# A change to a kernel

A Trainium2 kernel in raw Bass for eight cores. Each change is traced through the code before it is run; then its result is given, and at the end why.

## The inputs

From the reference program:

~~~python
kernel_name = 'mk_audio_tower_d1_tok_aud1d768_r4_ddd79c'
~~~

The reference program's inputs, by name, type and shape, before any split over the cores:

~~~text
x: float32 [8, 120000]
L0_tok_conv_w0: float32 [128, 1, 10]
L0_tok_ln_g0: float32 [128]
L0_tok_ln_b0: float32 [128]
L0_tok_conv_w1: float32 [128, 128, 3]
L0_tok_ln_g1: float32 [128]
L0_tok_ln_b1: float32 [128]
L0_tok_conv_w2: float32 [128, 128, 3]
L0_tok_ln_g2: float32 [128]
L0_tok_ln_b2: float32 [128]
L0_tok_conv_w3: float32 [128, 128, 3]
L0_tok_ln_g3: float32 [128]
L0_tok_ln_b3: float32 [128]
L0_tok_conv_w4: float32 [128, 128, 3]
L0_tok_ln_g4: float32 [128]
L0_tok_ln_b4: float32 [128]
L0_tok_conv_w5: float32 [128, 128, 2]
L0_tok_ln_g5: float32 [128]
L0_tok_ln_b5: float32 [128]
L0_tok_conv_w6: float32 [128, 128, 2]
L0_tok_ln_g6: float32 [128]
L0_tok_ln_b6: float32 [128]
L0_tok_fln_g: float32 [128]
L0_tok_fln_b: float32 [128]
L0_tok_proj_w: float32 [128, 192]
L0_tok_proj_b: float32 [192]
L0_attn_w_qkv: float32 [576, 192]
L0_attn_w_proj: float32 [192, 192]
L0_attn_b_proj: float32 [192]
L0_ffn_gate_weight: float32 [8, 192]
L0_ffn_gate_bias: float32 [8]
L0_ffn_w1: float32 [8, 128, 192]
L0_ffn_w2: float32 [8, 192, 128]
L0_ffn_w3: float32 [8, 128, 192]
L0_ffn_sw1: float32 [128, 192]
L0_ffn_sw2: float32 [192, 128]
L0_ffn_sw3: float32 [128, 192]
~~~

## The kernel

This version passes the check below. Parts that the changes do not touch are left out, as marked.

~~~python
# ... lines 1 to 3 stand in the diff
import concourse.bass as bass
from concourse import mybir
f32 = mybir.dt.float32
f16 = mybir.dt.float16
bf16 = mybir.dt.bfloat16
i32 = mybir.dt.int32
ACT = mybir.ActivationFunctionType
ALU = mybir.AluOpType
AX = mybir.AxisListType
CH = 128
BATCH, POS_ALL = 8, 374
CORES = 8
POS = -(-POS_ALL // CORES)
POS_PAD = POS + 1
SAMPLES = 320
X_ALL = 120000
TAPS = [10, 3, 3, 3, 3, 2, 2]
STEP0 = 4096
LAYER_COLS = [STEP0 >> l for l in range(6)]
STEPS = BATCH * POS_PAD * 64 // STEP0
BN = 6
EPS_SUM = CH * 1e-5
ROOT_CH = math.sqrt(CH)
QUAD, HALF = 4, 2
COLS = 512
XROWS = HALF * TAPS[0] * QUAD
SROWS = 3 * TAPS[0] * QUAD
X_LEN = STEP0 * (STEPS + 2) + 8
FRONT_SIZES = {"mask": XROWS, "chunk_sum": 8, "w0": CH, "w0_rows": QUAD * CH, "take_high": 1}
FRONT_COLS = sum(FRONT_SIZES.values())
FRONT_ENDS = np.cumsum(list(FRONT_SIZES.values())).tolist()
FRONT = {name: slice(end - size, end) for (name, size), end in zip(FRONT_SIZES.items(), FRONT_ENDS)}
MAGIC = float(0x5F1FFFF9)
NEWTON1 = (-0.703952253, 0.703952253 * 2.38924456)
NEWTON2 = (-0.5 * (1 + 3.2e-7), 1.5 * (1 + 3.2e-7))
G0, G1, G2, G3 = range(4)
FIRST = {G0: 1, G1: 1, G2: 1, G3: 2}
LAST = {G0: STEPS, G1: STEPS, G2: STEPS, G3: STEPS + 3}
UNITS = [("L0", 6), ("L0", 7), (G2, 0), (G2, 1), ("L0", 0), ("L0", 1), (G0, 0), ("L0", 2), (G0, 1), ("L0", 3),
         (G1, 0), ("L0", 4), (G1, 1), ("L0", 5), (G3, 0), (G3, 1)]
BEHIND = [1] * 4 + [0] * 12
UNIT = {kind: u for u, kind in enumerate(UNITS)}
BANK = [0, 1, 2, 0, 1, 2, 0, 1, 2, 0, 1, 2, 0, 1, 2, 1]
STAGE = [u % 4 for u in range(16)]
VECTOR_CASTS = [[], [UNIT[G2, 1]], [], [], [UNIT[G3, 0]]]
VECTOR_HIGH = [u for place in VECTOR_CASTS for u in place]
TILES = {G0: [(1, t) for t in range(8)], G1: [(1, t) for t in range(8, 16)],
# ... lines 51 to 62 stand in the diff
    return 0 if kind == "L0" else FIRST[kind]
def last_step(kind):
    return STEPS - 1 if kind == "L0" else LAST[kind]
def active(kind, s):
    return first_step(kind) <= s <= last_step(kind)
def layer_active(layer, s):
    return layer not in TAIL_STEPS or TAIL_STEPS[layer][0] <= s <= TAIL_STEPS[layer][1]
def tiles_of(g, s):
    return [(n, layer, t) for n, (layer, t) in enumerate(TILES[g]) if active(g, s) and layer_active(layer, s)]
def half_tiles(g, s, b):
    return [n for n, _, _ in tiles_of(g, s) if n // 4 == b]
def unit_active(u, s):
    kind, b = UNITS[u]
    return active(kind, s) if kind == "L0" else bool(half_tiles(kind, s, b))
def half_order(s):
    return (1, 0) if s > STEPS else (0, 1)
def halves(g):
    return [(s, b) for s in range(FIRST[g], LAST[g] + 1) for b in half_order(s) if half_tiles(g, s, b)]
def half_count(g, s, b):
    return halves(g).index((s, b)) + 1 if (s, b) in halves(g) else step_count(g, s)
def step_count(g, s):
    return sum(x <= s for x, _ in halves(g))
def halo_made(layer, n):
    kind = HALO_UNIT[layer][0]
    return all(active(kind, s) and layer_active(layer, s) for s in (n - 1, n))
def halo_count(layer, n):
    return sum(halo_made(layer, x) for x in range(n + 1))
def in_order(u, s):
    return ORDER.index((u, s)) + 1
def units_at(n):
    units = [u for u in range(16) if unit_active(u, n - BEHIND[u])]
    return units if n <= STEPS else sorted(units, key=lambda u: (UNITS[u] == (G3, 0), u))
# ... lines 95 to 105 left out
def conv_tower(nc, d, keep):
    lasting, gain_s, WH, WL, H5, M, bias, ones, wt, loads, splits = keep
    ident, gains = lasting[:, 0:128], lasting[:, 128:144]
    ctx = ExitStack()
    with ctx:
        def sb(name, shape, dt=f32):
            return ctx.enter_context(nc.sbuf_tensor(name, shape, dt))
        def ps(name, shape):
            return ctx.enter_context(nc.psum_tensor(name, shape, f32))
        def sem(name):
            return ctx.enter_context(nc.semaphore(name))
# ... lines 117 to 130 left out
        gram = sb("gram", [XROWS, XROWS])
        W0P = sb("w0_stacked", [SROWS, QUAD, CH], f16)
# ... lines 133 to 137 left out
        raw = [sb(f"raw_{n}", list(hi.shape)) for n, (_, hi, _) in enumerate(splits)]
        S = sb("windows_stacked", [SROWS, HALF, COLS], f16)
        H = [sb(f"act{l}", [128, 2, LAYER_COLS[l] + 2], f16) for l in range(5)]
# ... lines 141 to 146 left out
        PT1 = sb("proj_turned1", [128, 128])
        PT2 = sb("proj_turned2", [D2, 128])
        PB1 = sb("proj_b_turned1", [128, BROWS])
        PB2 = sb("proj_b_turned2", [D2, BROWS])
# ... lines 151 to 158 stand in the diff
        consts_in = sem("consts_in")
        w1_in = sem("layer_1_w_in")
        w_in = sem("w_in")
        lasting_in = sem("lasting_in")
# ... lines 163 to 172 left out
        join_in = sem("join_weights_in")
        proj_c = sem("proj_centred_done")
        proj_t = sem("proj_turned_done")
        proj_k = sem("proj_turns_kept")
        qkv_made = sem("proj_qkv_made")
        bias_cleared = sem("bias_buffers_cleared")
        bias_rounded = sem("bias_high_done")
        raw_in = sem("raw_in")
        mean_ready = sem("conv_w_mean_ready")
        row_mean = sem("w0_rows_mean_ready")
        first_weights = sem("layer_1_weights_ready")
# ... lines 184 to 190 stand in the diff
        z_ready = sem("z_ready")
        q_ready = sem("q_ready")
        v_ready = sem("v_ready")
        rx_ready = sem("rx_ready")
        r_ready = sem("r_ready")
        xn_done = sem("xn_done")
# ... lines 197 to 204 stand in the diff
        gelu_done = sem("gelu_done")
        high_done = {of: sem(f"high_done_{name}") for of, name in ((True, "vector"), (False, "scalar"))}
        low_done = sem("low_done")
        halo = [sem(f"halo{l}") for l in range(5)]
# ... lines 209 to 211 left out
        def every_target(u):
            kind, k = UNITS[u]
            if kind == "L0":
                return [(0, 1 + COLS * k, 0, COLS)]
            if kind == G0:
                return [(1, 1 + COLS * k, 0, COLS)]
            if kind == G1:
                return [(1, 1 + 1024 + COLS * k, 0, COLS)]
            if kind == G2:
# ... lines 221 to 228 left out
        def high_half(eng, u, n):
            s = n - BEHIND[u]
            eng.wait_ge(gelu_done, in_order(u, s))
            kind, part = UNITS[u]
            reader, at = {"L0": (G0 if part < 4 else G1, s), G0: (G2, s - 1), G1: (G2, s - 1),
                          G2: (G3, s), G3: (G3, s)}[kind]
            if at >= FIRST[reader]:
                half = {G2: 0, G3: 1}.get(kind)
                eng.wait_ge(y_ready[reader], step_count(reader, at) if half is None else half_count(reader, at, half))
# ... lines 238 to 240 left out
            for layer, col, c, cols in unit_target(u, s):
                dst, src = act_cols(layer, 0, col, cols, s), A[STAGE[u]][:, c:c + cols]
# ... lines 243 to 260 left out
        def keep_halo(eng, layer, n, reader, count):
            if not halo_made(layer, n):
                return
            eng.wait_ge(y_ready[reader], count)
            wait_low(eng, UNIT[HALO_UNIT[layer]], n - 1)
            last = LAYER_COLS[layer]
            (nc.vector if n > STEPS else nc.gpsimd).tensor_tensor(
                H[layer][:, :, 0:1], H[layer][:, :, last:last + 1], zeros[:], ALU.add).then_inc(halo[layer], 1)
# ... lines 269 to 277 left out
        def _(sp):
            sp.dma_start(front[:], d["front"]).then_inc(consts_in, 16)
            def load_windows(g):
                for j in range(HALF):
                    for k5 in range(2):
                        p = j * 40 + k5 * 20
                        start = (g + 1) * STEP0 + j * 2048 + k5
                        src = d["x5"][:, start:start + 2048]
                        sp.dma_start(X[p:p + 20, :], src.rearrange("k (q n) -> k q n", q=QUAD)).then_inc(x_in, 16)
            def stack_windows(j, g):
                for part, row in ((0, 0), (0, 80), (1, 40)):
                    if row == 0:
# ... lines 290 to 292 left out
                    sp.dma_start(S[row:row + 40, j, :], XHL[j * 40:j * 40 + 40, part, :]).then_inc(s_in[j], 16)
# ... lines 294 to 300 left out
            def step(n):
                if n <= STEPS:
                    if n >= 1:
                        sp.wait_ge(e_ready, in_order(UNIT["L0", 7], n - 1))
                    stack_windows(1, n - 1)
                if not active("L0", n):
                    return
                sp.wait_ge(e_ready, in_order(UNIT["L0", 3], n))
# ... lines 309 to 316 stand in the diff
                step(n)
                for dst, src, done in later[n * share:(n + 1) * share]:
                    sp.dma_start(dst, src).then_inc(done, 16)
            sp.wait_ge(x_in, 64 * (STEPS + 2))
            for j in range(HALF):
                sp.wait_ge(s_in[j], stacked(j, STEPS - 1))
            sp.wait_ge(later_in, 16 * (len(loads) - JOIN_LOADS))
        @block.tensor
        def _(pe):
            pe.wait_ge(lasting_in, 16)
            pe.wait_ge(w0_centred, 1)
            nc.tensor.transpose(GB[:, 0:TAPS[0]], w0c[:], ident[0:TAPS[0], 0:TAPS[0]]).then_inc(w0_turned, 1)
            pe.wait_ge(w0_expanded, 1)
            nc.tensor.matmul(GB[0:XROWS, 0:XROWS], w0x[:], w0x[:], start=True, stop=True).then_inc(w0_turned, 1)
            pe.wait_ge(w0_expanded, 2)
            def gram_z(g):
# ... lines 333 to 335 left out
                nc.tensor.matmul(GB[0:XROWS, :], gram[:], X[:], start=True, stop=True).then_inc(z_ready, 1)
# ... lines 337 to 342 left out
            def gram_r(g):
                pe.wait_ge(rx_ready, g + 2)
# ... lines 345 to 353 left out
            def conv(g, s, first=0, count=8, begins=None):
# ... lines 355 to 359 left out
                if begins:
                    before, at = {G0: (G3, s - 1), G1: (G2, s - 1), G3: (G0, s), G2: (G1, s)}[g]
                    if step_count(before, at):
                        pe.wait_ge(scaled[before], step_count(before, at))
# ... lines 364 to 367 left out
                for n, layer, t in mine:
                    at = s if g == G2 else s - 1
                    v = {1: UNIT["L0", t // 2], 2: UNIT[(G0, G1)[t // 4 % 2], t // 2 % 2],
                         3: UNIT[G2, t // 2 % 2], 4: UNIT[G3, 0], 5: UNIT[G3, 1]}[layer]
                    if t % 2 == 0:
                        wait_low(pe, v, at)
                    taps = TAPS[layer]
                    w = 3 * (layer - 1)
                    src = H[layer - 1]
# ... lines 377 to 383 left out
                    if n == half_tiles(g, s, n // 4)[-1]:
                        last.then_inc(y_ready[g], 1)
# ... lines 386 to 389 left out
            def turn(g, b, n):
# ... lines 391 to 394 left out
                pe.wait_ge(scaled[g], half_count(g, s, b))
# ... lines 396 to 471 left out
            def turn_projection():
                pe.wait_ge(proj_c, 2)
                pe.wait_ge(xn_done, STEPS + 1)
# ... lines 475 to 478 left out
            def with_qkv(dst, w1, w2, cols):
                nc.tensor.matmul(dst, w1[:], wt["qkv1"][:, cols], start=True, stop=False)
                nc.tensor.matmul(dst, w2[:], wt["qkv2"][:, cols], start=False, stop=True).then_inc(qkv_made, 1)
# ... lines 482 to 484 left out
            n = STEPS + 1
            turn_projection()
            conv(G3, n, 4, 3, begins=True)
            turn(G2, 0, n)
            turn(G2, 1, n)
            pe.wait_ge(proj_k, 4)
            with_qkv(join_q, PT1, PT2, slice(0, D))
            conv(G3, n, 0, 4)
            with_qkv(join_bias_q, PB1, PB2, slice(0, D))
            turn(G3, 1, n)
            with_qkv(join_bias_kv, PB1, PB2, slice(D, 3 * D))
            with_qkv(join_kv, PT1, PT2, slice(D, 3 * D))
            turn(G3, 0, n)
            keep_busy(FILL["layer 3 gelu"])
            n = STEPS + 2
            conv(G3, n, 4, 3, begins=True)
            keep_busy(FILL["layer 4 norm"])
            turn(G3, 1, n)
            keep_busy(FILL["layer 4 gelu"])
            n = STEPS + 3
            conv(G3, n, 4, 3, begins=True)
# ... lines 506 to 522 stand in the diff
            def chained(ins):
                done[0] += 1
                ins.then_inc(setup, 1)
                dve.wait_ge(setup, done[0])
            dve.wait_ge(consts_in, 16)
            chained(nc.vector.reduce_sum(w0sum[:], w0, AX.X))
            chained(nc.vector.tensor_scalar(w0sum[:], w0sum[:], -1.0 / CH, None, ALU.mult))
            nc.vector.tensor_tensor(w0c[:], w0, w0sum[:].to_broadcast([TAPS[0], CH]), ALU.add).then_inc(w0_centred, 1)
            chained(nc.vector.reduce_sum(row_sum[:], w0_rows, AX.X))
            nc.vector.tensor_scalar(row_sum[:], row_sum[:], -1.0 / CH, None, ALU.mult).then_inc(row_mean, 1)
            dve.wait_ge(w0_turned, 1)
            nc.vector.tensor_copy(
                w0x[:].rearrange("p (j k q) -> p j k q", j=HALF, q=QUAD),
                GB[:, 0:TAPS[0]].unsqueeze(1).unsqueeze(3).to_broadcast([128, HALF, TAPS[0], QUAD]),
            ).then_inc(w0_expanded, 1)
            dve.wait_ge(w0_turned, 2)
            nc.vector.tensor_tensor(gram[:], GB[0:XROWS, 0:XROWS], mask, ALU.mult).then_inc(w0_expanded, 1)
# ... lines 540 to 559 stand in the diff
                    dve.wait_ge(e_ready, in_order(UNIT["L0", QUAD - 1], 0))
                for j in range(HALF):
                    if g >= 0 and stacked(j, g - 1):
                        dve.wait_ge(s_in[j], stacked(j, g - 1))
                nc.vector.tensor_tensor(XN[:], GB[0:XROWS, :], X[:], ALU.mult).then_inc(xn_done, 1)
                dve.wait_ge(xn_done, g + 2)
# ... lines 566 to 584 stand in the diff
                    return
                before, at = {G0: (G3, s - 1), G3: (G0, s), G1: (G2, s - 1), G2: (G1, s)}[g]
                v = UNIT[before, b]
# ... lines 588 to 628 stand in the diff
                        high_half(dve, u, n)
            gram_q(-1)
            first = slice(0, TAPS[1])
            rest = slice(TAPS[1], 16)
# ... lines 633 to 639 stand in the diff
            chained(nc.vector.tensor_scalar(Wsum[:, first], Wsum[:, first], -1.0 / CH, None, ALU.mult))
            chained(nc.vector.tensor_tensor(W[:, first, :], W[:, first, :],
                                            Wsum[:, first].unsqueeze(2).to_broadcast([128, TAPS[1], CH]), ALU.add))
            chained(nc.vector.tensor_copy(WH[:, first, :], W[:, first, :]))
# ... lines 644 to 668 stand in the diff
                for w, mean, centred in ((wt["proj"], p_mean, Pc), (wt["proj_b"], pb_mean, pbc)):
                    chained(nc.vector.reduce_sum(mean[:], w[:], AX.X))
                    yield
                    chained(nc.vector.tensor_scalar(mean[:], mean[:], -1.0 / D, None, ALU.mult))
                    yield
                    nc.vector.tensor_tensor(centred[:], w[:], mean[:].to_broadcast(list(w.shape)), ALU.add).then_inc(proj_c, 1)
                    yield
                out_bias, low = slice(3 * D, 5 * D), slice(32, BROWS)
                chained(nc.vector.tensor_copy(bias[:, out_bias], wt["out_bias"][:]))
                yield
                nc.vector.tensor_tensor(bias[low, out_bias], wt["out_bias"][low, :], bias[low, out_bias], ALU.subtract)
# ... lines 680 to 717 stand in the diff
            low = slice(32, BROWS)
# ... lines 719 to 728 stand in the diff
            nc.scalar.activation(probe[:, 1:2], probe[:, 0:1], ACT.Gelu)
            act.wait_ge(row_link, 1)
            nc.scalar.activation(row_high[:], w0_rows, ACT.Copy).then_inc(row_link, 1)
            act.wait_ge(w_centred, 1)
            nc.scalar.activation(WH[:, TAPS[1]:, :], W[:, TAPS[1]:, :], ACT.Copy).then_inc(w_high, 1)
            act.wait_ge(lasting_in, 16)
            nc.scalar.activation(gain_s[:], gains[:, 0:8], ACT.Copy, scale=ROOT_CH).then_inc(gains_ready, 1)
            act.wait_ge(gains_ready, 1)
            act.wait_ge(act_zero, 2)
            def gelu(u, n):
                s = n - BEHIND[u]
                act.wait_ge(e_ready, in_order(u, s))
                prev = previous_user(STAGE, u, n)
                if prev:
                    wait_low(act, prev[0], prev[1])
                for layer, _, c, cols in unit_target(u, s):
# ... lines 745 to 750 stand in the diff
                        gelu(u, n)
# ... lines 752 to 764 stand in the diff
                             (PB1[:, 0:BROWS:32], join_turns[:, 256:257].to_broadcast([128, 2])),
                             (PB2[:, 0:BROWS:32], join_turns[0:D2, 257:258].to_broadcast([D2, 2]))):
# ... lines 767 to 774 stand in the diff
                if n == STEPS + 1:
                    act.wait_ge(qkv_made, 1)
                    nc.scalar.activation(M[:, 0:D], join_q, ACT.Copy)
                    act.wait_ge(qkv_made, 2)
                    nc.scalar.activation(bias[:, 0:D], join_bias_q, ACT.Copy).then_inc(bias_rounded, 1)
                    act.wait_ge(qkv_made, 3)
                    nc.scalar.activation(bias[:, D:3 * D], join_bias_kv, ACT.Copy).then_inc(bias_rounded, 1)
                    act.wait_ge(qkv_made, 4)
                    nc.scalar.activation(M[:, D:3 * D], join_kv, ACT.Copy)
# ... lines 784 to 789 stand in the diff
            for t, value in ((ones, 1.0), (PB1, 0.0), (PB2, 0.0)):
# ... lines 791 to 796 stand in the diff
            pool.wait_ge(row_link, 1)
            pool.wait_ge(row_link, 2)
            third = slice(0, SROWS // 3)
            nc.gpsimd.tensor_tensor(w0_low[:], w0_rows[third], row_high[third], ALU.subtract)\
                .then_inc(row_link, 1)
            pool.wait_ge(row_link, 3)
            nc.gpsimd.tensor_tensor(row_high[:], row_high[:], take_high.unsqueeze(2).to_broadcast([SROWS, QUAD, CH]),
# ... lines 804 to 818 stand in the diff
                        keep_halo(pool, 1, n, G2, step_count(G2, n - 1))
                    if kind == (G3, 0):
                        keep_halo(pool, 2, n, G3, step_count(G3, n))
                        keep_halo(pool, 3, n, G3, step_count(G3, n))
# ... lines 823 to 836 stand in the diff
GPOS = POS_PAD // GROUPS
TOK = BATCH * GPOS
NTOK = GROUPS * TOK
# ... lines 840 to 872 left out
def tokens_part(nc, keep, wt, out, S, link, out_left):
# ... lines 874 to 876 left out
    with ctx:
        def sb(name, shape, dt=f32):
            return ctx.enter_context(nc.sbuf_tensor(name, shape, dt))
# ... lines 880 to 893 left out
        VN = [sb(f"values_normed_halves{k}", [TOK, GROUPS, HEADS, VSLOT], f16) for k in range(2)]
        ident16 = sb("ident_f16", [128, 128], f16)
        Q = sb("queries", [GPOS, GROUPS, HEADS, SLOT])
        raw = sb("values_as_they_come", [TOK, GROUPS, D])
# ... lines 898 to 916 left out
        stats = sb("tstats", [TOK, 2, BN])
# ... lines 918 to 934 left out
        def wait_high(eng, n):
            eng.wait_ge(S["ex"], n + 1)
            eng.wait_ge(S["p_high_a" if n in SCALAR_HIGH else "p_high"], sum((u in SCALAR_HIGH) == (n in SCALAR_HIGH) for u in range(n + 1)))
# ... lines 938 to 951 left out
        def pair(banks, g):
            return B[banks[g // 2]][:, g % 2 * D:g % 2 * D + D]
        @block.tensor
        def _(pe):
# ... lines 956 to 958 left out
            def turn(src, bank, width, sem_):
# ... lines 960 to 988 left out
            for at, banks in ((D, (3, 2)), (0, (0, 1))):
                for g in range(GROUPS):
                    o = pair(banks, g)
                    nc.tensor.matmul(o, z[:, g_cols(g)], M[:, D + at:2 * D + at], start=True, stop=False)
                    nc.tensor.matmul(o, ones[:], bias[:, D + at:2 * D + at], start=False, stop=True).then_inc(S["qkv"], 1)
# ... lines 994 to 1028 left out
            for k in range(2):
                pe.wait_ge(S["mask"], k + 1)
                for made in ("vn", "vn_h") if k == 0 else ("vn_r",):
                    pe.wait_ge(S[made], 1)
# ... lines 1033 to 1060 left out
            def mix(g):
                pe.wait_ge(S["v_split"], 2)
                for done, made in (("p_high", False), ("p_high_a", True)):
                    pe.wait_ge(S[done], sum((u in SCALAR_HIGH) == made for u in range(CHUNK * (g + 1))))
                pe.wait_ge(S["p_low_v"], sum(u not in POOL_LOW for u in range(CHUNK * (g + 1))))
                pe.wait_ge(S["p_low_p"], sum(u in POOL_LOW for u in range(CHUNK * (g + 1))))
# ... lines 1067 to 1089 left out
            def out_proj(g):
                pe.wait_ge(S["ot_s"], 2 * (g + 1))
                nc.tensor.matmul(pair(KEPT, g), XT1[:, g_cols(g)], wt["op1"][:], start=False, stop=False)
                nc.tensor.matmul(pair(KEPT, g), XT2[:, g_cols(g)], wt["op2"][:], start=False, stop=(g != 0)).then_inc(S["op"], 1)
# ... lines 1094 to 1102 left out
            for g in range(GROUPS):
                pe.wait_ge(S["xn"], g + 1)
                for bank, width, cols in zip(NORMED_BANKS[g // 2], (128, D2), (slice(0, 128), slice(128, D))):
                    nc.tensor.transpose(B[bank][0:width, g_cols(g % 2)], xn[:, g, cols], ident).then_inc(S["yt"], 1)
# ... lines 1107 to 1156 left out
        def _(act):
            A = nc.scalar.activation
            act.wait_ge(S["e6"], 1)
            A(h6[:].rearrange("c (g b j) -> c b g j", g=GROUPS, b=BATCH),
              B[2][:, 0:NTOK].rearrange("c (b g j) -> c b g j", g=GROUPS, b=BATCH), ACT.Gelu, scale=gain_s[:, 6:7], bias=gains[:, 14:15]).then_inc(S["h6"], 1)
            for g in range(GROUPS):
                act.wait_ge(S["fl_e"], g + 1)
                A(z[:, g_cols(g)], B[FINAL_BANKS[g]][:, 0:TOK], ACT.Identity, scale=gain_s[:, 7:8], bias=gains[:, 15:16]).then_inc(S["z"], 1)
            act.wait_ge(S["tiny"], 1)
            A(tiny[:, 1:2], tiny[:, 0:1], ACT.Exp)
            for bank, some in ((3, slice(0, 2)), (2, slice(2, 3))):
                act.wait_ge(S["qkv"], some.stop)
                o = B[bank][:, 0:(some.stop - some.start) * D].rearrange("p (g c) -> p g c", c=D)
                A(v2[:, some, :], o, ACT.Square).then_inc(S["square"], 1)
                A(raw[:, some, :], o, ACT.Copy).then_inc(S["v_raw"], 1)
            act.wait_ge(S["r2"], 1)
            act.wait_ge(S["padded"], 3)
            for g in range(GROUPS):
                act.wait_ge(S["qkv"], GROUPS + max(g + 1, 2))
                A(K[:, g, :, 0:HD], pair((0, 1), g).rearrange("p (h d) -> p h d", h=HEADS), ACT.Copy,
                  scale=r2[:, g:g + 1]).then_inc(S["k_s"], 1)
            act.wait_ge(S["qkv"], 3 * GROUPS)
            for g in range(GROUPS):
                A(Q[:, g, :, 0:HD], pair((6, 7), g)[0:GPOS, :].rearrange("p (h d) -> p h d", h=HEADS), ACT.Copy,
                  scale=r2[0:GPOS, g:g + 1]).then_inc(S["q_s"], 1)
            act.wait_ge(S["kt"], 1)
            A(KT[0][:], B[0][:, 0:NTOK], ACT.Copy).then_inc(S["kt_s"], 1)
            act.wait_ge(S["vn_f"], 1)
            A(VN[0][:].rearrange("p g h d -> p (g h) d")[:, :, HD:2 * HD], vn[:], ACT.Copy).then_inc(S["vn_h"], 1)
            for c in range(1, CHUNKS):
                act.wait_ge(S["kt"], c + 1)
                A(KT[c][:], B[c][:, 0:NTOK], ACT.Copy).then_inc(S["kt_s"], 1)
            act.wait_ge(S["qt"], 1)
            for h in range(CHUNK):
                A(QB[:, :, h, :], B[7][:, 0:GROUPS * CHUNKS * GPOS].rearrange("p (n q) -> p n q", q=GPOS), ACT.Copy,
                  scale=wt["slots"][:, h:h + 1]).then_inc(S["qb"], 1)
            for k, p in VT_SCALAR:
                act.wait_ge(S["vt"], 3 * k + p + 1)
                A(VT[k][:, 2 * p:2 * p + 2, :], turned_values(k, p), ACT.Copy).then_inc(S["vt_s"], 1)
            for n in range(len(UNITS_VV)):
# ... lines 1197 to 1201 left out
                if n in SCALAR_HIGH:
                    A(unit_weights(0, n), scores, ACT.Exp, scale=0.25).then_inc(S["p_high_a"], 1)
                A(Pf[n % len(Pf)], scores, ACT.Exp, scale=0.25).then_inc(S["ex"], 1)
                for k, rows in enumerate((128, 64)):
                    if n == QX_AT[k]:
                        act.wait_ge(S["s0in"], k + 1)
                        A(S0[0:rows, k, :], S0[0:rows, k, :], ACT.Exp, scale=0.25).then_inc(S["ex0"], 1)
                if n == QW_AT:
                    for g in range(GROUPS):
                        act.wait_ge(S["p0t"], max(g + 1, 2))
                        A(P[0][:, g, :, 0:GPOS], query_weights_turned(g), ACT.Copy).then_inc(S["p0_high"], 1)
            A(tiny[:, 1:2], tiny[:, 0:1], ACT.Sigmoid)
            for g in range(GROUPS):
                act.wait_ge(S["ot"], 2 * (g + 1))
                A(XT1[:, g_cols(g)], B[MIXED_BANKS[g]][:, 0:TOK], ACT.Copy).then_inc(S["ot_s"], 1)
                A(XT2[:, g_cols(g)], B[MIXED_BANKS[g]][0:D2, TOK:2 * TOK], ACT.Copy).then_inc(S["ot_s"], 1)
            for n, some in enumerate((slice(0, 2), slice(2, 3))):
                cols, wide = slice(some.start * TOK, some.stop * TOK), slice(0, (some.stop - some.start) * TOK)
                act.wait_ge(S["yt"], 2 * some.stop)
                A(YH[:, cols], B[NORMED_BANKS[n][0]][:, wide], ACT.Copy).then_inc(S["yh"], 1)
                A(YS[0:D2, cols], B[NORMED_BANKS[n][1]][0:D2, wide], ACT.Copy).then_inc(S["yh"], 1)
            act.wait_ge(S["xn"], GROUPS)
            for n, some in enumerate((slice(0, 2), slice(2, 3))):
                A(h0[:, some, :], B[KEPT[n]][:, 0:(some.stop - some.start) * D].rearrange("p (g d) -> p g d", d=D), ACT.Copy).then_inc(S["h0"], 1)
# ... lines 1226 to 1233 left out
        def _(dve):
            v = nc.vector
            count = [0]
            def chained(ins):
                count[0] += 1
                ins.then_inc(link, 1)
                dve.wait_ge(link, count[0])
            def rsqrt(source, n, low=None, eps=None, factor=1.0, dst=None, done=None):
                x, y0, xy, a, y1 = (t[:, 0:n] for t in rt)
                y1 = y1 if dst is None else dst
# ... lines 1244 to 1257 left out
            squares = halves[:, :, 2]
# ... lines 1259 to 1266 left out
            v.tensor_tensor(TA[:], B[0][:, 0:NTOK].rearrange("p (g c) -> p g c", g=GROUPS),
                            r[:, 0:GROUPS].unsqueeze(2).to_broadcast([TOK, GROUPS, CH]), ALU.mult).then_inc(S["t6"], 1)
# ... lines 1269 to 1290 left out
            v.tensor_tensor(vn[:], raw[:].rearrange("p g (h d) -> p (g h) d", h=HEADS),
                            r.unsqueeze(2).to_broadcast([TOK, GROUPS * HEADS, HD]), ALU.mult).then_inc(S["vn_f"], 1)
            dve.wait_ge(S["vn_f"], 1)
            first, second = (VN[k][:].rearrange("p g h d -> p (g h) d") for k in range(2))
            high, low = first[:, :, 0:HD], first[:, :, 2 * HD:3 * HD]
            chained(v.tensor_copy(high, vn[:]))
            v.tensor_tensor(low, vn[:], high, ALU.subtract).then_inc(S["vn"], 1)
# ... lines 1298 to 1341 left out
            def normed_low(n, some):
                cols, wide = slice(some.start * TOK, some.stop * TOK), slice(0, (some.stop - some.start) * TOK)
# ... lines 1344 to 1378 left out
            def before(x, k, n, order, pairs):
                shape = [TOK, GROUPS, n, n]
# ... lines 1381 to 1414 left out
        def _(pool):
# ... lines 1416 to 1446 left out
        def _(sp):
# ... lines 1448 to 1451 left out
JOIN_LOADS = 5
WEIGHTS = {
# ... lines 1454 to 1458 left out
def audio_tower(nc, d, out):
    ctx = ExitStack()
    with ctx:
        def sb(name, shape, dt=f32):
            return ctx.enter_context(nc.sbuf_tensor(name, shape, dt))
        S = {n: ctx.enter_context(nc.semaphore("s_" + n)) for n in TOKEN_SIGNALS}
        link = ctx.enter_context(nc.semaphore("token_link"))
# ... lines 1466 to 1468 left out
        WH = sb("conv_w_high", [128, 16, CH], f16)
        WL = sb("conv_w_low", [128, 16, CH], f16)
        M = sb("proj_qkv", [128, 3 * D])
# ... lines 1472 to 1475 left out
        src = {
# ... lines 1477 to 1481 left out
        loads = [(wt[n][:], src[n]) for n in WEIGHTS]
        splits = []
        for n, shape in SPLIT.items():
            for part, rows in (("a", 128), ("b", D2))[:1 if n == "w2" else 2]:
                hi = sb(f"w_{n}{part}_high", [128, *shape], f16)
                lo = sb(f"w_{n}{part}_low", [rows, *shape], f16)
                wt[f"{n}{part}h"], wt[f"{n}{part}l"] = hi, lo
                srcs = [(0, d[n][0:128])] if part == "a" else [(0, d[n][128:D]), (D2, d[n][128:D])]
# ... lines 1490 to 1493 left out
def layout(inputs):
# ... lines 1495 to 1529 left out
    place = np.arange(TOK)[:, None] % GPOS == np.arange(GPOS)[None, :]
    near_v = np.concatenate([place, np.where(place, 0.0, -VV_FAR)], axis=1).astype(np.float32)
    earlier = np.tril(np.ones((EXPERTS, EXPERTS), np.float32), -1).reshape(1, -1)
    made = {
# ... lines 1534 to 1542 left out
    made = {k: np.ascontiguousarray(a) for k, a in made.items()}
# ... lines 1544 to 1558 left out
~~~

## The check

Each version is built for the chip and then run in the instruction-level simulator with its race detector on. The run must end, and the outputs must be finite and agree with the reference within bounds. A version can fail by a data race, a semaphore race, a deadlock, NaN or inf, wrong values, a read of memory that it has not written, or a refusal by the build. The simulator fills memory that was never written with NaN and refuses most reads of bytes that still belong to an earlier tile. The race detector takes semaphore waits and drains, with what follows from them, as order. Queue order serves between TensorE's matmuls and transposes, except in the row-tile case below; on another engine it does not order a compute instruction's write after an earlier compute instruction's read, whatever the distance. It also counts as data races, when nothing orders them, two engines on one PSUM bank and 32-partition quadrant, reads included; two matmuls from different row tiles of one tiling mode into one bank and quadrant; and two Pool instructions in which different Q7 cores both read or both write the same 16 partitions, the cores being counted from each operand's start partition. A wait on an engine's compute instruction covers its earlier compute instructions. Most reads of SBUF or PSUM bytes last written under another tensor's name are refused, padding included.

## Change 1, to the kernel above

~~~diff
--- before.py
+++ after.py
@@ -1,3 +1,4 @@
+import itertools
 import math
 from contextlib import ExitStack
 import numpy as np
@@ -51,12 +52,14 @@
          G2: [(2, t) for t in range(8)],
          G3: [(3, t) for t in range(4)] + [(4, 0), (4, 1), (5, 0)]}
 YPAIR = {G0: 0, G1: 1, G3: 0, G2: 1}
-SPLIT_STEPS = {STEPS + 1: [0, 1, 2, 3, 4], STEPS + 2: [5, 6]}
-JOIN_STEP, JOIN_GROUPS, JOIN_AT = 2, (G0, G1), (2,)
+SPLIT_STEPS = {2: [0, 1, 2], 3: [3], 4: [4], 5: [5], 6: [6]}
+SPLIT_EXPERTS = 3
+SPLIT_BEHIND = [("L0", 7), ("L0", 1), (G0, 1), (G1, 0), ("L0", 5)]
+JOIN_STEP, JOIN_GROUPS = 2, (G0, G1)
 FILL = {"layer 3 gelu": 8, "layer 4 norm": 6, "layer 4 gelu": 6, "layer 5 norm": 6, "layer 5 gelu": 6,
         "layer 6 norm": 10, "layer 6 gelu": 2, "last norm": 12, "experts norm": 8, "experts input": 4}
-GRAM_OPS, GRAM_FROM = 7, 3
-EARLY_OPS = 2
+ROOT_BEFORE = {("L0", 6): (G2, 1), (G2, 0): (G0, 0), (G0, 0): (G1, 0), ("L0", 3): (G3, 0)}
+GRAM_ROOT_BEFORE = ("L0", 5)
 TAIL_STEPS = {3: (2, STEPS + 1), 4: (3, STEPS + 2), 5: (4, STEPS + 3)}
 HALO_UNIT = [("L0", 7), (G1, 1), (G2, 1), (G3, 0), (G3, 1)]
 def first_step(kind):
@@ -151,8 +154,12 @@
         zeros = sb("zeros", [128, 2, 1], f16)
         A = [sb(f"gelu{k}", [128, COLS]) for k in range(4)]
         T = [sb(f"scaled{k}", [128, 8, CH]) for k in range(2)]
-        stats = sb("stats", [128, 4, BN])
-        rs = {k: [sb(f"rsqrt_{k}_{n}", [128, w]) for n in range(5)] for k, w in (("g", 8), ("x", 32))}
+        stats = [sb(f"stats{g}", [128, 4, BN]) for g in range(4)]
+        padded = [sb(f"padded_squares{g}", [128, 8]) for g in range(4)]
+        roots = [sb(f"one_over_root{g}", [128, 8]) for g in range(4)]
+        power = sb("minus_half", [128, 32])
+        gram_squares = sb("window_squares", [128, 32])
+        gram_roots = sb("window_roots", [128, 32])
         Y = [ps(f"Y{k}", [128, 8, CH]) for k in range(2)]
         E = [ps(f"E{k}", [128, COLS]) for k in range(3)]
         GB = ps("gram_bank", [128, COLS])
@@ -184,7 +191,6 @@
         probe_zero = sem("table_probe_zero")
         split_high = sem("split_high_done")
         tail_low = sem("tail_low_done")
-        tail_link = sem("tail_link")
         row_link = sem("w0_rows_link")
         w_centred = sem("conv_w_centred")
         w_high = sem("conv_w_high_done")
@@ -197,8 +203,12 @@
         xhl_done = sem("xhl_done")
         s_in = [sem(f"s_in{j}") for j in range(HALF)]
         xhigh = sem("xhigh_done")
-        gram_link = sem("gram_link")
-        link = {g: sem(f"norm_link{g}") for g in range(4)}
+        gram_summed = sem("gram_summed")
+        gram_rooted = sem("gram_rooted")
+        summed = {g: sem(f"stats_ready{g}") for g in range(4)}
+        rooted = {g: sem(f"root_ready{g}") for g in range(4)}
+        power_set = sem("minus_half_set")
+        eps_added = sem("eps_added")
         y_ready = {g: sem(f"y_ready{g}") for g in range(4)}
         scaled = {g: sem(f"scaled{g}") for g in range(4)}
         e_ready = sem("e_ready")
@@ -309,8 +319,8 @@
                 stack_windows(0, n)
                 sp.wait_ge(xn_done, n + 2)
                 load_windows(n + 1)
-            later = [(dst, src, join_in) for dst, src in loads[:JOIN_LOADS]]
-            later += [(w[row:row + src.shape[0]], src, raw_in) for w, (srcs, _, _) in zip(raw, splits) for row, src in srcs]
+            later = [(w[row:row + src.shape[0]], src, raw_in) for w, (srcs, _, _) in zip(raw, splits) for row, src in srcs]
+            later += [(dst, src, join_in) for dst, src in loads[:JOIN_LOADS]]
             later += [(dst, src, later_in) for dst, src in loads[JOIN_LOADS:]]
             share = -(-len(later) // STEPS)
             for n in range(STEPS + 1):
@@ -506,17 +516,21 @@
             keep_busy(FILL["layer 5 norm"])
             turn(G3, 1, n)
             keep_busy(FILL["layer 5 gelu"])
-        def rsqrt_ops(tiles, source, n, at=0):
-            x, y0, xy, a, y1 = (t[:, at:at + n] for t in tiles)
-            v = nc.vector
-            yield lambda: v.tensor_scalar(x, source, 0.0, EPS_SUM, ALU.max, ALU.add)
-            yield lambda: v.tensor_scalar(y0.bitcast(i32), x.bitcast(i32), -0.5, MAGIC, ALU.mult, ALU.add)
-            yield lambda: v.tensor_tensor(xy, x, y0, ALU.mult)
-            yield lambda: v.scalar_tensor_tensor(a, xy, NEWTON1[0], y0, ALU.mult, ALU.mult)
-            yield lambda: (v.scalar_tensor_tensor(y0, a, NEWTON1[1], y0, ALU.add, ALU.mult),
-                           v.scalar_tensor_tensor(xy, a, NEWTON1[1], xy, ALU.add, ALU.mult))[-1]
-            yield lambda: v.scalar_tensor_tensor(a, xy, NEWTON2[0], y0, ALU.mult, ALU.mult)
-            yield lambda: v.scalar_tensor_tensor(y1, a, NEWTON2[1], y0, ALU.add, ALU.mult)
+        def every_square(g, wide):
+            squares = stats[g][:].rearrange("p a (t x) -> p (a t) x", x=3)[:, :, 2]
+            return squares[:, wide]
+        def root_places(g, s):
+            places = [n for n, _, _ in tiles_of(g, s)]
+            return slice(places[0] // 4 * 4, places[-1] // 4 * 4 + 4)
+        def root_pieces(g, s):
+            whole = s <= STEPS and (g, s) != (G2, STEPS)
+            if whole:
+                return [(root_places(g, s), [b for b in range(2) if half_tiles(g, s, b)])]
+            return [(slice(4 * b, 4 * b + 4), [b]) for b in half_order(s) if half_tiles(g, s, b)]
+        def every_piece(g):
+            return [(s, wide, bs) for s in range(FIRST[g], LAST[g] + 1) for wide, bs in root_pieces(g, s)]
+        def root_count(g, s, b):
+            return [n + 1 for n, (at, _, bs) in enumerate(every_piece(g)) if at == s and b in bs][0]
         @block.vector
         def _(dve):
             done = [0]
@@ -540,20 +554,14 @@
             def gram_q(g):
                 dve.wait_ge(z_ready, g + 2)
                 nc.vector.tensor_tensor(Q[:], GB[0:XROWS, :], X[:], ALU.mult).then_inc(q_ready, 1)
-            def gram_rsqrt_ops(g):
+            def gram_sum(g):
                 dve.wait_ge(v_ready, g + 2)
-                base = GRAM_OPS * (g + 1)
-                for n, op in enumerate(rsqrt_ops(rs["x"], GB[:, 0:32], 32)):
-                    if n:
-                        dve.wait_ge(gram_link, base + n)
-                    yield op().then_inc(gram_link, 1)
-                dve.wait_ge(gram_link, base + GRAM_OPS)
-                r = rs["x"][4][:].rearrange("p (a q) -> p a q", q=QUAD).unsqueeze(2)
+                nc.vector.tensor_scalar(gram_squares[:], GB[:, 0:32], 0.0, EPS_SUM, ALU.max, ALU.add).then_inc(gram_summed, 1)
+            def gram_expand(g):
+                dve.wait_ge(gram_rooted, g + 2)
+                r = gram_roots[:].rearrange("p (a q) -> p a q", q=QUAD).unsqueeze(2)
                 nc.vector.tensor_copy(RX[:].rearrange("p (a k q) -> p a k q", k=TAPS[0], q=QUAD),
                                       r.to_broadcast([128, 4 * HALF, TAPS[0], QUAD])).then_inc(rx_ready, 1)
-            def gram_rsqrt(g):
-                for _ in gram_rsqrt_ops(g):
-                    pass
             def gram_scale(g):
                 dve.wait_ge(r_ready, g + 2)
                 if g == 0:
@@ -566,19 +574,19 @@
                 nc.vector.tensor_copy(XHL[:, 0, :], XN[:]).then_inc(xhigh, 1)
                 dve.wait_ge(xhigh, g + 2)
                 nc.vector.tensor_tensor(XHL[:, 1, :], XN[:], XHL[:, 0, :], ALU.subtract).then_inc(xhl_done, 1)
-            every_square = stats[:].rearrange("p a (t x) -> p (a t) x", x=3)[:, :, 2]
-            norm_links = {g: [0] for g in range(4)}
-            def statistics(g, s, places, links, count):
+            def statistics(g, s, b):
+                places = half_tiles(g, s, b)
+                if not places:
+                    return
+                dve.wait_ge(y_ready[g], half_count(g, s, b))
                 y = Y[YPAIR[g]]
                 for p in sorted({n // 2 for n in places}):
                     if 2 * p + 1 in places:
                         pair = y[:, 2 * p:2 * p + 2, :].rearrange("p t c -> p c t")
                     else:
                         pair = y[:, 2 * p, :].unsqueeze(2).to_broadcast([128, CH, 2])
-                    made = nc.vector.bn_stats(stats[:, p, :], pair)
-                count[0] += 1
-                made.then_inc(links, 1)
-                dve.wait_ge(links, count[0])
+                    made = nc.vector.bn_stats(stats[g][:, p, :], pair)
+                made.then_inc(summed[g], 1)
             def scale(g, s, b):
                 places = half_tiles(g, s, b)
                 if not places:
@@ -588,41 +596,11 @@
                 before = [x for x in ORDER if x[0] == v and x[1] <= at]
                 if before:
                     dve.wait_ge(e_ready, in_order(*before[-1]))
+                dve.wait_ge(rooted[g], root_count(g, s, b))
                 p = slice(places[0], places[-1] + 1)
                 nc.vector.tensor_tensor(T[YPAIR[g]][:, p, :], Y[YPAIR[g]][:, p, :],
-                                        rs["g"][4][:, p].unsqueeze(2).to_broadcast([128, len(places), CH]),
+                                        roots[g][:, p].unsqueeze(2).to_broadcast([128, len(places), CH]),
                                         ALU.mult).then_inc(scaled[g], 1)
-            def first_statistics(g, s):
-                dve.wait_ge(y_ready[g], half_count(g, s, 0))
-                statistics(g, s, half_tiles(g, s, 0), link[g], norm_links[g])
-            def norm(g, s, and_gram=False, begun=False):
-                if not begun and half_tiles(g, s, 0):
-                    first_statistics(g, s)
-                if half_tiles(g, s, 1):
-                    dve.wait_ge(y_ready[g], half_count(g, s, 1))
-                    statistics(g, s, half_tiles(g, s, 1), link[g], norm_links[g])
-                gram = gram_rsqrt_ops(s) if and_gram else iter(())
-                for n, op in enumerate(rsqrt_ops(rs["g"], every_square, 8)):
-                    norm_links[g][0] += 1
-                    op().then_inc(link[g], 1)
-                    if n >= GRAM_FROM:
-                        next(gram, None)
-                    if g in JOIN_GROUPS and s >= JOIN_STEP and n in JOIN_AT:
-                        next(join, None)
-                    dve.wait_ge(link[g], norm_links[g][0])
-                for b in range(2):
-                    scale(g, s, b)
-                    next(gram, None)
-                for _ in gram:
-                    pass
-            def norm_half_ops(g, s, b, links, made):
-                dve.wait_ge(y_ready[g], half_count(g, s, b))
-                statistics(g, s, half_tiles(g, s, b), links, made)
-                for op in rsqrt_ops(rs["g"], every_square[:, 4 * b:4 * b + 4], 4, 4 * b):
-                    made[0] += 1
-                    op().then_inc(links, 1)
-                    yield
-                    dve.wait_ge(links, made[0])
             def cast(place, n):
                 for u in VECTOR_CASTS[place]:
                     if unit_active(u, n - BEHIND[u]):
@@ -633,7 +611,8 @@
             dve.wait_ge(w_in, 16)
             chained(nc.vector.reduce_sum(Wsum[:, rest], W[:, rest, :], AX.X))
             nc.vector.tensor_scalar(Wsum[:, rest], Wsum[:, rest], -1.0 / CH, None, ALU.mult).then_inc(mean_ready, 1)
-            gram_rsqrt(-1)
+            gram_sum(-1)
+            gram_expand(-1)
             gram_scale(-1)
             dve.wait_ge(w1_in, 16)
             chained(nc.vector.reduce_sum(Wsum[:, first], W[:, first, :], AX.X))
@@ -644,25 +623,36 @@
             nc.vector.tensor_tensor(WL[:, first, :], W[:, first, :], WH[:, first, :], ALU.subtract).then_inc(first_weights, 1)
             def step(n):
                 if active(G2, n - 1):
-                    norm(G2, n - 1, begun=True)
+                    statistics(G2, n - 1, 1)
+                    for b in range(2):
+                        scale(G2, n - 1, b)
                 cast(0, n)
-                if active(G0, n):
-                    norm(G0, n)
-                cast(1, n)
-                if active(G1, n):
-                    norm(G1, n)
-                cast(2, n)
+                for place, g in ((1, G0), (2, G1)):
+                    if active(g, n):
+                        for b in range(2):
+                            statistics(g, n, b)
+                        if g in JOIN_GROUPS and n >= JOIN_STEP:
+                            next(join, None)
+                        for b in range(2):
+                            scale(g, n, b)
+                    cast(place, n)
                 if active("L0", n):
                     gram_q(n)
                 if active(G3, n):
-                    norm(G3, n, active("L0", n))
-                elif active("L0", n):
-                    gram_rsqrt(n)
+                    for b in range(2):
+                        statistics(G3, n, b)
+                if active("L0", n):
+                    gram_sum(n)
+                if active(G3, n):
+                    for b in range(2):
+                        scale(G3, n, b)
+                if active("L0", n):
+                    gram_expand(n)
                 cast(3, n)
                 if active("L0", n):
                     gram_scale(n)
                 if active(G2, n) and n < STEPS:
-                    first_statistics(G2, n)
+                    statistics(G2, n, 0)
                 cast(4, n)
             def centre_projection():
                 dve.wait_ge(join_in, 16 * JOIN_LOADS)
@@ -680,38 +670,26 @@
             join = centre_projection()
             for n in range(STEPS + 1):
                 step(n)
-            def finish(u, n, between=iter(())):
+            def finish(u, n):
                 if UNITS[u] == (G3, 0):
                     keep_halo(dve, 3, n, G3, half_count(G3, n, 1))
                 if UNITS[u] == (G3, 1):
                     keep_halo(dve, 4, n, G3, half_count(G3, n, 1))
                 if vector_high(u, n - BEHIND[u]):
                     high_half(dve, u, n)
-                    next(between, None)
                 low_half(dve, u, n)
-                next(between, None)
             n = STEPS + 1
             for _ in join:
                 pass
-            other_links = [0]
-            first = norm_half_ops(G2, n - 1, 0, link[G2], norm_links[G2])
-            second = norm_half_ops(G2, n - 1, 1, tail_link, other_links)
-            for _ in first:
-                next(second)
-            scale(G2, n - 1, 0)
-            for _ in second:
-                pass
-            scale(G2, n - 1, 1)
-            early = norm_half_ops(G3, n, 1, link[G3], norm_links[G3])
-            for _ in range(EARLY_OPS):
-                next(early)
-            finish(UNIT[G2, 0], n, early)
-            finish(UNIT[G2, 1], n, early)
-            for _ in early:
-                pass
+            for b in range(2):
+                statistics(G2, n - 1, b)
+            for b in range(2):
+                scale(G2, n - 1, b)
+            statistics(G3, n, 1)
+            finish(UNIT[G2, 0], n)
             scale(G3, n, 1)
-            for _ in norm_half_ops(G3, n, 0, link[G3], norm_links[G3]):
-                pass
+            finish(UNIT[G2, 1], n)
+            statistics(G3, n, 0)
             scale(G3, n, 0)
             finish(UNIT[G3, 1], n)
             finish(UNIT[G3, 0], n)
@@ -719,10 +697,10 @@
             dve.wait_ge(bias_rounded, 2)
             for cols, row in ((slice(D, 3 * D), join_bias_kv), (slice(0, D), join_bias_q)):
                 nc.vector.tensor_tensor(bias[low, cols], row[low], bias[low, cols], ALU.subtract)
-            norm(G3, n + 1)
-            finish(UNIT[G3, 1], n + 1)
-            norm(G3, n + 2)
-            finish(UNIT[G3, 1], n + 2)
+            for at in (n + 1, n + 2):
+                statistics(G3, at, 1)
+                scale(G3, at, 1)
+                finish(UNIT[G3, 1], at)
         @block.scalar
         def _(act):
             act.wait_ge(probe_zero, 1)
@@ -745,6 +723,10 @@
                     ins = nc.scalar.activation(A[STAGE[u]][:, c:c + cols], E[BANK[u]][:, c:c + cols], ACT.Gelu,
                                                scale=gain_s[:, layer:layer + 1], bias=gains[:, 8 + layer:9 + layer])
                 ins.then_inc(gelu_done, 1)
+            def split(n):
+                for k in SPLIT_STEPS.get(n, []):
+                    act.wait_ge(raw_in, 16 * sum(len(srcs) for srcs, _, _ in splits[:k + 1]))
+                    nc.scalar.activation(splits[k][1][:], raw[k][:], ACT.Copy).then_inc(split_high, 1)
             def step(n):
                 for u in range(16):
                     if unit_active(u, n - BEHIND[u]):
@@ -752,13 +734,11 @@
                     v, at = (u - 1, n) if u else (15, n - 1)
                     if v not in VECTOR_HIGH and unit_active(v, at - BEHIND[v]):
                         high_half(act, v, at)
+                    if UNITS[u] == ("L0", 7):
+                        split(n)
             for n in range(STEPS + 1):
                 step(n)
             high_half(act, 15, STEPS)
-            def split(n):
-                act.wait_ge(raw_in, 16 * sum(len(srcs) for srcs, _, _ in splits))
-                for k in SPLIT_STEPS.get(n, []):
-                    nc.scalar.activation(splits[k][1][:], raw[k][:], ACT.Copy).then_inc(split_high, 1)
             act.wait_ge(proj_t, 1)
             act.wait_ge(bias_cleared, 3)
             for dst, src in ((PT1[:], join_turns[:, 0:128]), (PT2[:], join_turns[0:D2, 128:256]),
@@ -767,8 +747,6 @@
                 nc.scalar.activation(dst, src, ACT.Copy).then_inc(proj_k, 1)
             for n in range(STEPS + 1, STEPS + 4):
                 for u in units_at(n):
-                    if UNITS[u] == (G3, 1):
-                        split(n)
                     gelu(u, n)
                     if not vector_high(u, n - BEHIND[u]):
                         high_half(act, u, n)
@@ -784,6 +762,7 @@
         @block.gpsimd
         def _(pool):
             nc.gpsimd.memset(probe[:], 0.0).then_inc(probe_zero, 1)
+            nc.gpsimd.memset(power[:], -0.5).then_inc(power_set, 1)
             for layer in range(5):
                 nc.gpsimd.memset(H[layer][:, :, 0:1], 0.0)
             nc.gpsimd.memset(H5[:, :, (STEPS + 2) * 128:], 0.0)
@@ -791,6 +770,7 @@
                 nc.gpsimd.memset(t[:], value).then_inc(bias_cleared, 1)
             nc.gpsimd.memset(zeros[:], 0.0).then_inc(act_zero, 2)
             pool.wait_ge(act_zero, 2)
+            pool.wait_ge(power_set, 1)
             pool.wait_ge(row_mean, 1)
             nc.gpsimd.tensor_tensor(w0_rows, w0_rows, row_sum[:].unsqueeze(2).to_broadcast([SROWS, QUAD, CH]), ALU.add)\
                 .then_inc(row_link, 1)
@@ -804,15 +784,50 @@
                                     ALU.mult).then_inc(row_link, 1)
             pool.wait_ge(row_link, 4)
             nc.gpsimd.tensor_tensor(W0P[:], w0_rows, row_high[:], ALU.add).then_inc(w0_stacked, 1)
+            def gram_root(g):
+                pool.wait_ge(gram_summed, g + 2)
+                if g >= 0:
+                    pool.wait_ge(rx_ready, g + 1)
+                nc.gpsimd.tensor_tensor(gram_roots[:], gram_squares[:], power[:], ALU.pow).then_inc(gram_rooted, 1)
+            padded_count = [0]
+            def root(g, s):
+                if not active(g, s):
+                    return
+                for wide, bs in root_pieces(g, s):
+                    pool.wait_ge(summed[g], max(half_count(g, s, b) for b in bs))
+                    nc.gpsimd.tensor_scalar(padded[g][:, wide], every_square(g, wide), 0.0, EPS_SUM, ALU.max, ALU.add)\
+                        .then_inc(eps_added, 1)
+                    padded_count[0] += 1
+                    pool.wait_ge(eps_added, padded_count[0])
+                    nc.gpsimd.tensor_tensor(roots[g][:, wide], padded[g][:, wide], power[:, wide], ALU.pow).then_inc(rooted[g], 1)
+            gram_root(-1)
             rest = slice(TAPS[1], 16)
             pool.wait_ge(mean_ready, 1)
             nc.gpsimd.tensor_tensor(W[:, rest, :], W[:, rest, :], Wsum[:, rest].unsqueeze(2).to_broadcast([128, 16 - TAPS[1], CH]),
                                     ALU.add).then_inc(w_centred, 1)
             pool.wait_ge(w_high, 1)
             nc.gpsimd.tensor_tensor(WL[:, rest, :], W[:, rest, :], WH[:, rest, :], ALU.subtract).then_inc(weights_ready, 1)
+            def split_low(k, cols):
+                _, hi, lo = splits[k]
+                p = lo.shape[0]
+                pool.wait_ge(split_high, k + 1)
+                nc.gpsimd.tensor_tensor(lo[:, cols], raw[k][0:p, cols], hi[0:p, cols], ALU.subtract)
+            def split_pieces(n):
+                for k in SPLIT_STEPS.get(n, []):
+                    wide = splits[k][1].shape[1]
+                    for first in range(0, wide, SPLIT_EXPERTS):
+                        yield k, slice(first, min(first + SPLIT_EXPERTS, wide))
             def step(n):
-                for u in units_at(n):
-                    kind = UNITS[u]
+                pieces = split_pieces(n)
+                for u, kind in enumerate(UNITS):
+                    if kind in ROOT_BEFORE:
+                        g, behind = ROOT_BEFORE[kind]
+                        if (g, n - behind) != (G2, STEPS):
+                            root(g, n - behind)
+                    if kind == GRAM_ROOT_BEFORE and active("L0", n):
+                        gram_root(n)
+                    if not unit_active(u, n - BEHIND[u]):
+                        continue
                     if kind == ("L0", 0):
                         keep_halo(pool, 0, n, G0, step_count(G0, n))
                     if kind == (G0, 0):
@@ -823,14 +838,16 @@
                     if kind == (G3, 1):
                         keep_halo(pool, 4, n, G3, step_count(G3, n))
                     low_half(pool, u, n)
+                    if kind in SPLIT_BEHIND:
+                        for piece in itertools.islice(pieces, 1):
+                            split_low(*piece)
+                for piece in pieces:
+                    split_low(*piece)
             for n in range(STEPS + 1):
                 step(n)
-            for n in sorted(SPLIT_STEPS):
-                for k in SPLIT_STEPS[n]:
-                    _, hi, lo = splits[k]
-                    p = lo.shape[0]
-                    pool.wait_ge(split_high, k + 1)
-                    nc.gpsimd.tensor_tensor(lo[:], raw[k][0:p], hi[0:p], ALU.subtract)
+            root(G2, STEPS)
+            for s in range(STEPS + 1, STEPS + 4):
+                root(G3, s)
 D = 192
 D2 = D - 128
 GROUPS = 3
~~~

### Trace

1. Hunks, in diff order.
 - `itertools` is imported.
 - Constants: `SPLIT_STEPS` moves to steps 2..6. `SPLIT_BEHIND`, `ROOT_BEFORE` and `GRAM_ROOT_BEFORE` are new. The old interleave constants go.
 - Buffers: one `stats` and the `rs` tiles become per-group `stats[g]`, `padded[g]` and `roots[g]`, plus `power`, `gram_squares` and `gram_roots`.
 - Semaphores: `tail_link`, `gram_link` and `link` go. `gram_summed`, `gram_rooted`, `summed`, `rooted`, `power_set` and `eps_added` come.
 - SP: raw loads (`raw_in`) now come before the join loads.
 - Helpers `rsqrt_ops` are replaced by `every_square`, `root_places`, `root_pieces` and `root_count`.
 - Vector: gram and group norms split into statistics, a wait for Pool's root, and scale. Tail order is rewritten.
 - Scalar: `split(n)` moves into the main steps, after `("L0", 7)`, with partial `raw_in` waits.
 - Pool: `power` memset, `gram_root`, `root`, and split low halves in pieces among the steps.

2. Numbers: POS = 47, POS_PAD = 48, STEPS = 8*48*64/4096 = 6. G0, G1 and G2 run 1..6 and G3 runs 2..9. Layer 3 runs 2..7, layer 4 runs 3..8, layer 5 runs 4..9. Growth of SBUF is a few small tiles against ten removed ones, so no space sum is needed.

3. Power and the Pool operands. `memset(power[:], -0.5).then_inc(power_set, 1)` is followed by `pool.wait_ge(power_set, 1)` before any pow. All operands of `root` and `gram_root` are SBUF tiles starting at partition 0, so Pool meets no PSUM and every instruction uses the same core split. The gram PSUM read stays on Vector in `gram_sum`. The Trainium skill does not say whether Pool takes pow.

4. Is `gram_squares` or `gram_roots` overwritten too early? `gram_sum(g+1)` follows `gram_expand(g)`, which waited `gram_rooted >= g+2`, so Pool's read is over. `gram_root` waits `rx_ready >= g+1`, so the previous expand has finished reading the roots. First trip: `gram_summed >= 1`, then `gram_rooted` 1, matching `gram_expand(-1)`. These close.

5. Are `padded[g]` and `roots[g]` safe across steps? Pool waits `summed[g] >= half_count`. Vector gives that increment after `scale(g, s-1, ...)`, which itself waited `rooted[g]`. That orders both the previous pow's read of `padded` and the scale's read of `roots`. `stats[g]` is rewritten by Vector only after the same scale. At G2 step 6 the pieces are 0:4 and 4:8, with `rooted` indices 6 and 7. `root_count` gives the same, since `every_piece` is in Pool's order. At G3 step 7 the order is half 1 then half 0 on both sides. Inside `root`, `eps_added` orders the read after write. These close.

6. Can Pool and Vector wait on each other? At step n Pool first takes root (G2, n-1), whose sums Vector makes first. Root (G0, n) stands before the low half of (G2, 0); conv G0 reads L0 parts at n-1, already written. Root (G1, n) stands before low (G0, 0); conv G1 needs L0 6 and 7 at n-1, whose low halves are units 0 and 1 of this step. Root (G3, n) stands before low (L0, 3); its inputs are G2 and G3 outputs of n-1, with G2's low halves at units 2 and 3. The gram root stands before (L0, 5), after the G3 root, as Vector orders them. No cycle appears in the printed lines.

7. Does each root read only sums that exist? Group G3 has places 0..3 (layer 3), 4 and 5 (layer 4), 6 (layer 5). At s=2, `root_places` gives 0:4, written. At s=3 places are 0..5, giving slice 0:8. `statistics` writes `stats[3][:, p, :]` for p = 0, 1, 2 only. `every_square(G3, 0:8)` also reads elements 2 and 5 of `stats[3][:, 3, :]`, first written at s=4. The old single `stats` had those bytes from G1. No new line clears `stats[3]`, so this is a read of the NaN fill. The resulting `roots[3][:, 6:8]` is not used at s=3, since scale takes 0:6, and s=4 makes it anew; no output is touched. Whether the simulator stops on such a value is open. This is a real fault of kind G or E, met at step 3.

8. The split loads. SP issues `sp.dma_start(dst, src).then_inc(done, 16)` for all raw loads on one semaphore, `raw_in`, several in a row per step, with no wait between those of one share. The old scalar code waited for the sum over all `splits`, the final total. Now it waits `16 * sum(len(srcs) for srcs, _, _ in splits[:k+1])`. An "a" split has one source and a "b" split two, so the first split waits 16 while later loads of the same share add to the same semaphore.

9. Does anything make 16 mean "the first load landed"? The Trainium skill's DMA page says completion is not FIFO per issuing engine, and that with two DMAs in flight on one semaphore the later one's early increments can fill the count. SP takes no `raw_in` wait between issues. Its waits in `step(n)` are on `e_ready`, `xn_done` and window semaphores, none incremented by a raw load. ACT reaching step 2 says nothing of raw landing either. So `act.wait_ge(raw_in, 16)` can be met by load 1's increments while `raw[0]` is still being written, and `activation(splits[0][1][:], raw[0][:])` reads it. The same holds for every prefix except the last, k = 6, whose total covers everything. The share is at least two, because 10 raw loads (four "a", three "b" with two each, if seven splits) plus five join loads over six steps give 3 or more. The fault is structural on every schedule.

10. Split low halves: `split_high >= k+1` follows ACT's in-order copies, and the pieces cover the expert axis in threes. Pool's wait covers ACT's copy and what ACT had waited for before it, so for the DMA it adds no ordering beyond ACT's `raw_in` wait. The tail on Vector calls `statistics(G3, at, 1)` for 8 and 9, whose half 1 is slice 4:8, already written. `finish` keeps its halo and low calls. These close.

11. Weighing: two faults stand. The partial `raw_in` waits are met first, at step 2, and are a wait that increments of different DMAs can satisfy, with the read of `raw[0]` behind it. The unwritten G3 sums come at step 3 and feed only unused values. The forecast is a semaphore race on `raw_in`, with the uninitialised read as the alternative.

Verdict before the run: it fails with a semaphore race (chance of passing: 8 in 100).

### Result

The version failed with a semaphore race.

~~~text
SemaphoreRace: Activation (I-3158) waits for semaphore $187 raw_in >= 16, which can be met by SP (I-81) (incremented it to 16) and also by SP (I-105) (incremented it to 128): on hardware the wait may pass after either.
~~~

## Trying a fix

Step 9 found it: `raw_in >= 16` (I-3158) counts increments from both I-81 and I-105. Each split needs its own count. The patch also cures step 7's unwritten sums and delays `JOIN_STEP`, because raw loads now push the join loads past SP step 1.

~~~diff
--- before.py
+++ after.py
@@ -56,5 +56,5 @@
 SPLIT_EXPERTS = 3
 SPLIT_BEHIND = [("L0", 7), ("L0", 1), (G0, 1), (G1, 0), ("L0", 5)]
-JOIN_STEP, JOIN_GROUPS = 2, (G0, G1)
+JOIN_STEP, JOIN_GROUPS = 4, (G0, G1)
 FILL = {"layer 3 gelu": 8, "layer 4 norm": 6, "layer 4 gelu": 6, "layer 5 norm": 6, "layer 5 gelu": 6,
         "layer 6 norm": 10, "layer 6 gelu": 2, "last norm": 12, "experts norm": 8, "experts input": 4}
@@ -185,5 +185,5 @@
         bias_cleared = sem("bias_buffers_cleared")
         bias_rounded = sem("bias_high_done")
-        raw_in = sem("raw_in")
+        raw_in = [sem(f"raw_in{n}") for n in range(len(splits))]
         mean_ready = sem("conv_w_mean_ready")
         row_mean = sem("w0_rows_mean_ready")
@@ -320,5 +320,6 @@
                 sp.wait_ge(xn_done, n + 2)
                 load_windows(n + 1)
-            later = [(w[row:row + src.shape[0]], src, raw_in) for w, (srcs, _, _) in zip(raw, splits) for row, src in srcs]
+            later = [(w[row:row + src.shape[0]], src, landed)
+                     for w, (srcs, _, _), landed in zip(raw, splits, raw_in) for row, src in srcs]
             later += [(dst, src, join_in) for dst, src in loads[:JOIN_LOADS]]
             later += [(dst, src, later_in) for dst, src in loads[JOIN_LOADS:]]
@@ -522,5 +523,5 @@
         def root_places(g, s):
             places = [n for n, _, _ in tiles_of(g, s)]
-            return slice(places[0] // 4 * 4, places[-1] // 4 * 4 + 4)
+            return slice(places[0] // 4 * 4, places[-1] + 1)
         def root_pieces(g, s):
             whole = s <= STEPS and (g, s) != (G2, STEPS)
@@ -726,5 +727,5 @@
             def split(n):
                 for k in SPLIT_STEPS.get(n, []):
-                    act.wait_ge(raw_in, 16 * sum(len(srcs) for srcs, _, _ in splits[:k + 1]))
+                    act.wait_ge(raw_in[k], 16 * len(splits[k][0]))
                     nc.scalar.activation(splits[k][1][:], raw[k][:], ACT.Copy).then_inc(split_high, 1)
             def step(n):
~~~

Each wait now takes its semaphore's full total. At G3 step 3 the root reads 0:6, all written. I-81 to I-105 leave room for one step boundary, so the share is 4 to 7: raw loads are issued by SP step 2, join loads by step 3. Vector waiting at step 2 would withhold G0's scale, which SP's `e_ready` wait needs; step 4 avoids that, and the tail drains `join`. Risks are six more semaphores, left-out `raw_in` or `JOIN_STEP` uses, and Pool's pow. Chance of passing: 77 in 100.

The patched version passed the check.

The run confirms that the patched version passes; it was not run on a chip. The semaphores per split cure the race. The slice hunk and `JOIN_STEP` were not tested alone. The share of 4 to 7, and so the blocked join, is inferred from instruction numbers, since the lengths of `loads` and `splits` stand in left-out lines, so the `JOIN_STEP` hunk may have been unneeded. That hunk drops four of ten `next(join, None)` calls in the main steps, two each at steps 2 and 3. `centre_projection` has seven yields, so eight calls run it to its end; six calls leave its last two pieces, the copy and the subtraction of `out_bias`, to the tail.

## Why change 1 failed

The deciding rule is in the Trainium skill's DMA page: when DMAs in flight share a semaphore, early engine increments of a later one can fill the count, so a prefix total does not say that the loads of that prefix landed. Before the change, ACT waited for the sum over all `splits`, a total that only every load together can reach.

A chip could be harmed: the ACT copy of `raw[0]` can read bytes not yet landed if load 0 is late (not run).

The trace in hindsight. Step 9 decided it; step 8 set up the loads and prefix waits correctly. Step 9's count of 10 raw loads holds: `SPLIT_STEPS` names seven splits and only `w2` lacks a "b", so four "a" and three "b" give 4 + 3*2 = 10. Step 2 is false in calling the new tiles a few against ten removed: fifteen tiles replace eleven, for 128 bytes more per partition, which does not change its conclusion. Step 9's "structural on every schedule" holds for the ambiguous wait; stale bytes are only possible. Step 7's read of unwritten `stats[3][:, 3, :]` at s = 3 is gone from the patched version, whose slice ends at 6 there, so neither run says whether the check would stop on it. Step 6 looked for cycles but left out the join: it did not ask whether Vector's wait on `join_in` at step 2 still closes once the raw loads come first. No run settles that either, since the patched version moved the wait. Step 3 left open whether Pool takes pow; the patched version passed with it.

To carry over. When a wait for all DMAs on a shared semaphore is turned into waits for a growing prefix, check that every increment outside the prefix is ordered after the wait, or after the increments that the wait counts. Where one is not, order it so, or give each group of loads its own semaphore and wait for that group's full total.
